# A change to a kernel

A Trainium2 kernel in raw Bass. Each change is traced through the code before it is run; then its result is given, and at the end why.

## The inputs

From the reference program:

~~~python
kernel_name = 'mk_gps_d2_gnn_r8_07d691'
~~~

The reference program's inputs, by name, type and shape:

~~~text
x: float32 [2000, 256]
src: int32 [64000]
dst: int32 [64000]
edge_attr_128: float32 [64000, 128]
edge_attr_16: float32 [64000, 16]
edge_attr_4: float32 [64000, 4]
edge_weight: float32 [64000]
L0_gnn_w1: float32 [256, 64]
L0_gnn_b1: float32 [64]
L0_gnn_kw1: float32 [128, 32]
L0_gnn_kb1: float32 [32]
L0_gnn_kw2: float32 [32, 4160]
L0_gnn_kb2: float32 [4160]
L0_gnn_w2: float32 [64, 256]
L0_gnn_b2: float32 [256]
L0_gnn_g_in: float32 [256]
L0_gnn_be_in: float32 [256]
L0_gnn_m_in: float32 [256]
L0_gnn_v_in: float32 [256]
L0_gnn_g_msg: float32 [64]
L0_gnn_be_msg: float32 [64]
L0_gnn_m_msg: float32 [64]
L0_gnn_v_msg: float32 [64]
L0_gnn_g_upd: float32 [64]
L0_gnn_be_upd: float32 [64]
L0_gnn_m_upd: float32 [64]
L0_gnn_v_upd: float32 [64]
L0_gnn_g_out: float32 [256]
L0_gnn_be_out: float32 [256]
L0_gnn_m_out: float32 [256]
L0_gnn_v_out: float32 [256]
L0_mix_w_qkv: float32 [256, 768]
L0_mix_b_qkv: float32 [768]
L0_mix_kln_g: float32 [32]
L0_mix_kln_b: float32 [32]
L0_mix_vln_g: float32 [32]
L0_mix_vln_b: float32 [32]
L0_mix_w1: float32 [256, 256]
L0_mix_b1: float32 [256]
L0_mix_w2: float32 [256, 256]
L0_mix_b2: float32 [256]
L0_ffn_weight: float32 [256, 256]
L0_ffn_bias: float32 [256]
L1_gnn_W_up0: float32 [64, 64]
L1_gnn_W_up1: float32 [64, 64]
L1_gnn_M1: float32 [16, 64]
L1_gnn_M2: float32 [64, 64]
L1_gnn_M3: float32 [64, 64]
L1_gnn_M4: float32 [64, 256]
L1_gnn_W_lin0: float32 [64, 64]
L1_gnn_W_lin1: float32 [64, 64]
L1_gnn_Wsc0: float32 [64, 64]
L1_gnn_Wsc1: float32 [64, 64]
L1_gnn_Wc0: float32 [64, 5]
L1_gnn_Wc1: float32 [64, 4]
L1_gnn_WB0: float32 [64, 64]
L1_gnn_WB1: float32 [64, 64]
L1_gnn_gamma0: float32 [64]
L1_gnn_beta0: float32 [64]
L1_gnn_gamma1: float32 [64]
L1_mix_Wqkv: float32 [1536, 256]
L1_mix_Wout: float32 [256, 512]
L1_mix_bout: float32 [256]
L1_ffn_attention_mask: float32 [8, 1, 1, 512]
L1_ffn_wr: float32 [256, 1]
L1_ffn_br: float32 [1]
L1_ffn_w1: float32 [256, 1024]
L1_ffn_b1: float32 [1024]
L1_ffn_w2: float32 [1024, 256]
L1_ffn_b2: float32 [256]
~~~

## The kernel

This version passes the check below. Parts that the changes do not touch are left out, as marked.

~~~python
from contextlib import ExitStack
import concourse.bass as bass
from concourse import mybir
F32 = mybir.dt.float32
I32 = mybir.dt.int32
F32R = mybir.dt.float32r
BF16 = mybir.dt.bfloat16
ALU = mybir.AluOpType
ACT = mybir.ActivationFunctionType
AX = mybir.AxisListType
P = 128
N, D, E = 2000, 256, 64000
# ... lines 13 to 15 left out
ET = E // P
WIN = 8
NW = N + WIN
H = 64
KH = 32
GR = 5
QT = ET // 4
QB = 5
NB = QT // QB
XT_ = QT + 2
CH = H + 1 + KH
# ... lines 27 to 40 left out
NSLOT = 3
NCH = 500
# ... lines 43 to 45 left out
ARENA = 32256
# ... lines 47 to 51 left out
    def take(self, n):
        a = self.at
        self.at += n
        assert self.at <= self.end, (self.at, self.end)
        return self.tensor[:, a:a + n]
def build(nc, A, out):
    ctx = ExitStack()
    with ctx:
# ... lines 60 to 63 left out
        arena = sb("arena", ARENA)
# ... lines 65 to 76 left out
        W2S = sb("W2S", 16 * H)[:, :].rearrange("p (q j) -> p q j", q=16)
        wfT = sb("wfT", 512)[:, :].rearrange("p (k c) -> p k c", k=2)
        ps = ctx.enter_context(nc.psum_tensor("ps", [P, 8, 512], F32))
        sm = Area(small, 0, SMALL)
        ident = sm.take(P)
        iota8 = sm.take(WIN)
# ... lines 83 to 88 left out
        bns = sm.take(6)
        bnb = sm.take(6)
        bnt = sm.take(6)
# ... lines 92 to 98 stand in the diff
        bq = sm.take(2)
        b1c = sm.take(2)
        b2c = sm.take(2)
# ... lines 102 to 118 left out
        def rows(off):
            return arena[:, off:off + NT * D].rearrange("p (t d) -> p t d", d=D)
        def cols(off, k=2):
            return arena[:, off:off + k * NPAD].rearrange("p (k n) -> p k n", k=k)
        YT = cols(0)
        ROW = rows(4096)
        YROW = rows(8192)
        LT = cols(12288)
        H1T = LT
        MO = cols(4096)
        MT = arena[0:H, 16384:16384 + NPAD]
# ... lines 130 to 137 stand in the diff
        a1 = Area(arena, 28672, 32256)
        wkv = a1.take(1024).rearrange("p (k c) -> p k c", k=2)
        wqT = a1.take(512).rearrange("p (k c) -> p k c", k=2)
        w1m = a1.take(512).rearrange("p (k c) -> p k c", k=2)
        w1p = a1.take(512).rearrange("p (k c) -> p k c", k=2)
        w2m = a1.take(512).rearrange("p (k c) -> p k c", k=2)
        mask32 = a1.take(P)
# ... lines 145 to 151 stand in the diff
        gkv = r0.take(512)
        bkvr = r0.take(512)[0:1, :]
        bkv = r0.take(512)
        KVM = r0.take(2 * P).rearrange("p (g c) -> p g c", g=2)
        AM = r0.take(512).rearrange("p (g c) -> p g c", g=2)
        GM = r0.take(512).rearrange("p (g c) -> p g c", g=2)
        dr = arena[0:125, 0:512]
# ... lines 159 to 162 left out
        a2 = Area(arena, 20480, 20736)
        bu = a2.take(256).rearrange("p (k c) -> p k c", k=2)
        a2 = Area(arena, 23552, 26752)
# ... lines 166 to 173 left out
        woT = arena[:, 30848:31872].rearrange("p (k c) -> p k c", k=4)
        mask64 = arena[:, 31872:32000]
        VS1 = arena[:, 32000:32016].rearrange("p (u h) -> p u h", u=2)
        KVM1 = arena[:, 30336:30848].rearrange("p (g c) -> p g c", g=4)
        K1 = [ring[:, 6720:7232], arena[:, 29824:30336]]
# ... lines 179 to 181 left out
        acc1 = arena[:, 4096:4096 + NA * NPAD].rearrange("p (h n) -> p h n", h=NA)
        a3 = Area(arena, 4096 + NA * NPAD, 23552)
        G1 = a3.take(NSLOT * 4 * D).rearrange("p (g s c) -> p g s c", g=NSLOT, s=4)
        Q = a3.take(2 * 4 * 8 * H).rearrange("p (g s c) -> p g s c", g=2, s=4)
        EV = a3.take(2 * 9 * H).rearrange("p (g b c) -> p g b c", g=2, c=H)
        SS = a3.take(3 * 8 * 32).rearrange("p (o s k w) -> p o s k w", o=3, s=8, k=4)
        OH = a3.take(8 * WIN).rearrange("p (s w) -> p s w", s=8)
        a3b = Area(arena, 26752, 29824)
# ... lines 190 to 195 left out
        AR = arena[:, 18432:22528].rearrange("p (t b c) -> p t b c", b=4, c=64)
        BR = arena[:, 26752:30848].rearrange("p (t b c) -> p t b c", b=4, c=64)
        TMP = [arena[:, 22528 + 512 * i:23040 + 512 * i].rearrange("p (t c) -> p t c", c=64) for i in range(4)]
        BT = cols(12320)
        Y1 = cols(8192)
        OT = cols(18432)
        HT = cols(12320, 8)
        WB = arena[:, 28704:28704 + NPAD]
# ... lines 204 to 216 left out
        mtab = nc.dram_tensor("mtab", [NPAD, H], F32, kind="Internal").ap()
        utab = nc.dram_tensor("utab", [NPAD, D], F32, kind="Internal").ap()
        lod = nc.dram_tensor("lod", [ET], F32, kind="Internal").ap()
        S = {n: sem(n) for n in (
            "s_zero", "s_idx", "s_const", "s_x", "s_w0", "s_lod", "s_lo", "s_npass", "s_dve", "s_span",
# ... lines 222 to 228 stand in the diff
            "s_kvm1", "s_A1", "s_Am1", "s_G1", "s_Gm1",
            "s_y1", "s_y1e", "s_acc1", "s_mlp", "s_silu", "s_tpw", "s_prod", "s_seg1", "s_ev", "s_turn", "s_rmw1", "s_oh",
            "s_ar", "s_are", "s_b", "s_bt", "s_bte", "s_o", "s_oe", "s_nr", "s_nre", "s_nvar", "s_nstd",
# ... lines 232 to 234 left out
        gath = [sem(f"gath{k}") for k in range(4)]
# ... lines 236 to 240 left out
        def fills(n, of, slots):
            return len(range(n % slots, of, slots))
        turned = ps[:, 5, 0:32 * NA]
        pick = ident.rearrange("p (t k w) -> p k t w", t=4, k=4)
        def sums(t):
            return turned.rearrange("p (h w) -> p h w", h=NA)[:, :, WIN * t:WIN * t + WIN]
        def half_of(c):
            return slice(c % 2 * H, (c % 2 + 1) * H)
        def vload(eng):
            eng.wait_ge(S["s_npass"], 1)
            return eng.value_load(npassI[0:1, 0:1], min_val=1, max_val=N // WIN + 1)
        @block.sync
        def _(sp):
# ... lines 254 to 261 left out
            ld(ident, A["ident"], "s_const")
            ld(iota8, A["iota8"], "s_const")
            ld(bnv.rearrange("p v c -> p (v c)"), A["bnv"], "s_const")
            ld(ones, A["ones"], "s_const")
            ld(src[:, :], A["src_l"], "s_const")
# ... lines 267 to 273 stand in the diff
                           (wkv.rearrange("p k c -> p (k c)"), "wkv"), (wqT.rearrange("p k c -> p (k c)"), "wqT"),
                           (w1m.rearrange("p k c -> p (k c)"), "w1m"), (w1p.rearrange("p k c -> p (k c)"), "w1p"),
                           (w2m.rearrange("p k c -> p (k c)"), "w2m"), (W2S.rearrange("p q j -> p (q j)"), "W2S"),
                           (wfT.rearrange("p k c -> p (k c)"), "wfT")):
                ld(d_, A[n_], "s_w0")
# ... lines 279 to 283 left out
            sp.dma_start(LO[:, :], lod.rearrange("(a n) -> a n", a=1).broadcast_to([P, ET])).then_inc(S["s_lo"], 16)
# ... lines 285 to 288 left out
            with sp.Fori(0, npass) as j:
                for n in range(QT):
                    sp.wait_ge(S["s_e"], j * QT + max(n - 3, -1) + 2)
                    sp.dma_start(EA[:, n % 3, :], A["eaT"][:, n * 512:(n + 1) * 512]).then_inc(eal[n % 3], 16)
                for k in range(3):
                    sp.wait_ge(eal[k], (j + 1) * fills(k, QT, 3) * 16)
                    sp.sem_inc(S["s_step"], 1)
            sp.wait_ge(S["s_ue"], 4)
            for d_, n_ in ((wkv1.rearrange("p k c -> p (k c)"), "wkv1"), (wq1.rearrange("p k c -> p (k c)"), "wq1"),
                           (woT.rearrange("p k c -> p (k c)"), "woT"), (bu.rearrange("p k c -> p (k c)"), "bu"),
                           (m1, "m1"), (m2, "m2"), (m3, "m3"), (m4, "m4"), (mask64, "mask64")):
                ld(d_, A[n_], "s_w1")
            sp.wait_ge(S["s_o0"], 8)
            for d_, n_ in ((wl.rearrange("p k c -> p (k c)"), "wl"), (bdb.rearrange("p k c -> p (k c)"), "bdb"),
# ... lines 303 to 305 left out
                ld(d_, A[n_], "s_w4")
# ... lines 307 to 310 left out
            with sp.Fori(0, npass) as j:
                sp.wait_ge(S["s_mlp"], j * MLPS + 9)
                sp.sem_inc(S["s_step"], 1)
                with sp.Fori(0, RBS) as i:
                    for k in range(3):
                        sp.wait_ge(S["s_mlp"], j * MLPS + 9 * i + 3 * k + 1)
                        for h in range(2):
                            sp.dma_start(RBF[h * H:h * H + 16, k, :],
                                         A["rbf"][bass.ds((3 * i + k) * 32 + 16 * h, 16), :]).then_inc(rbl[k], 16)
                for k in range(3):
                    sp.wait_ge(rbl[k], (j + 1) * RBS * 32)
                    sp.sem_inc(S["s_step"], 1)
# ... lines 323 to 330 left out
        def _(pool):
            npass = vload(pool)
            pool.wait_ge(S["s_mtab"], 16)
            with pool.Fori(0, npass) as j:
                for n in range(QT):
                    pool.wait_ge(S["s_seg"], j * QT + max(n - 4, -1) + 2)
                    pool.sem_inc(S["s_step"], 1)
                    for k in range(4):
                        pool.indirect_dma_start(MR[:, n % 4, k, 0:H], None, mtab,
                                                bass.IndirectOffsetOnAxis(ap=src[:, 4 * n + k:4 * n + k + 1], axis=0)
                                                ).then_inc(gath[n % 4], 16)
            pool.wait_ge(S["s_utab"], 32)
            with pool.Fori(0, npass) as j:
                for n in range(NQ):
                    pool.wait_ge(S["s_prod"], j * NQ + n + 1)
                    pool.sem_inc(S["s_step"], 1)
                    for k in range(4):
# ... lines 348 to 351 left out
                        else:
                            pool.dma_start(G1[0:1, n % NSLOT, k, 0:H], mtab[0:1, :]).then_inc(g1l[n % NSLOT], 16)
        @block.scalar
        def _(act):
            def rows_and_std(v):
                if v:
                    for i in range(NT // 2):
                        act.wait_ge(rowT[v], i + 1)
                        act.activation(ROW[:, 2 * i:2 * i + 2, :].rearrange("p t d -> p (t d)"),
                                       ps[:, 4 + i % 4, :], ACT.Copy).then_inc(row[v], 1)
                act.wait_ge(lnvar[v], 1)
                act.activation(std, var, ACT.Sqrt).then_inc(lnstd[v], 1)
            def cols_out(v):
                for i in range(NT // 2):
                    c, k = divmod(i, 2)
                    act.wait_ge(colT[v], i + 1)
                    act.activation(YT[:, k, 512 * c:512 * c + 512], ps[:, i % 4, :], ACT.Copy).then_inc(col[v], 1)
# ... lines 369 to 374 left out
            for k in range(2):
                act.activation(LT[:, k, :], YT[:, k, :], ACT.Relu, bias=bnb[:, k:k + 1],
                               scale=bns[:, k:k + 1]).then_inc(S["s_lt"], 1)
            for c in range(4):
# ... lines 379 to 412 stand in the diff
                if k == 0:
                    act.wait_ge(S["s_con"], j * NB + max(b - 2, -1) + 2)
                act.activation(OU[:, b % 2, :, 32 * k:32 * k + 32].rearrange("p q (t w) -> p q t w", t=4),
                               ps[:, 2 + n % 2, :].rearrange("p (t q w) -> p q t w", t=4, q=16),
                               ACT.Copy).then_inc(S["s_oc"], 1)
            def contracted(j, b):
                act.wait_ge(S["s_con"], j * NB + b + 2)
                act.wait_ge(S["s_rmw"], (j * NB + max(b - 2, -1) + 1) * 20 + 1)
                act.activation(UB[:, b % 2, :], ps[:, 5, 0:160], ACT.Copy).then_inc(S["s_conc"], 1)
            def mix(j, n):
                t, k = divmod(n - MIX0, 4)
                if 0 <= t < NT and k == 0:
# ... lines 425 to 427 left out
                    act.activation(KC[:, t % 3, :, :].rearrange("p g c -> p (g c)"), ps[:, 6, :], ACT.Copy)
# ... lines 429 to 434 left out
                if n in H1AT:
                    i = H1AT.index(n)
                    c, o = divmod(i, 2)
# ... lines 438 to 440 left out
                    act.activation(H1T[:, o, 512 * c:512 * c + 512], ps[:, 6 + i % 2, :], ACT.Gelu,
                                   bias=bvec[:, o:o + 1]).then_inc(S["s_h1e"], 1)
                if n in MOAT:
                    i = MOAT.index(n)
                    c, o = divmod(i, 2)
                    act.wait_ge(S["s_mm"], j * 8 + i + 1)
                    act.activation(MO[:, o, 512 * c:512 * c + 512], ps[:, 6 + i % 2, :], ACT.Identity,
# ... lines 448 to 462 stand in the diff
                act.wait_ge(S["s_u"], c + 1)
                act.activation(U[half_of(c), NCH * c:NCH * (c + 1)], ps[half_of(c), c, 0:NCH], ACT.Relu,
                               bias=bnb[half_of(c), 3:4], scale=bns[half_of(c), 3:4]).then_inc(S["s_ue"], 1)
# ... lines 466 to 469 left out
            for i in range(NT // 2):
                act.wait_ge(S["s_up"], i + 1)
                act.activation(UPR[:, 2 * i:2 * i + 2, :].rearrange("p t d -> p (t d)"), ps[:, 4 + i % 4, :],
                               ACT.Copy).then_inc(S["s_upr"], 1)
# ... lines 474 to 477 left out
            def collect(j, n, par):
                act.wait_ge(S["s_seg1"], j * NQ + n + 3)
                act.wait_ge(S["s_turn"], j * (NQ + 1) + n + 1)
                sg = ps[:, 4, :].rearrange("p (b c) -> p b c", c=H)
                act.activation(EV[:, par, 0:4, :], sg[:, 0:4, :], ACT.Copy)
                act.activation(EV[:, par, 4:9:2, :], sg[:, 5:8, :], ACT.Copy)
                act.activation(EV[:, par, 5:8:2, :], sg[:, 4:5, :].broadcast_to([P, 2, H]), ACT.Copy).then_inc(S["s_ev"], 1)
# ... lines 485 to 489 left out
            def mix1(j, n):
                t, f = divmod(n, 7)
                c = j * NT + t
                if t < NT and f == 1:
                    act.wait_ge(S["s_k1"], c + 1)
                    act.wait_ge(S["s_kvt1"], j * NT + max(t - 1, 0) + 1)
                    act.activation(K1[t % 2], ps[:, 6, :], ACT.Copy)
# ... lines 497 to 510 left out
                if n == 7 * NT + 5:
                    act.wait_ge(S["s_A1"], j + 1)
                    for h in range(2):
                        v = act.activation(AM1[:, 2 * h:2 * h + 2, :].rearrange("p g c -> p (g c)"), ps[:, 6 + h, :],
                                           ACT.Copy)
                    v.then_inc(S["s_Am1"], 1)
                if n == 7 * NT + 8:
                    act.wait_ge(S["s_G1"], j + 1)
                    act.activation(GM1.rearrange("p g c -> p (g c)"), ps[:, 6, :], ACT.Copy).then_inc(S["s_Gm1"], 1)
            act.memzero(acc1[:, 3:NA, :]).then_inc(S["s_acc1"], 1)
            act.sem_inc(S["s_ev"], 2)
            act.sem_inc(S["s_v1n"], 1)
# ... lines 523 to 534 left out
            for i in range(NT // 2):
                act.wait_ge(S["s_ar"], i + 1)
                act.activation(AR[:, 2 * i:2 * i + 2, :, :].rearrange("p t b c -> p (t b c)"), ps[:, 4 + i % 4, :],
                               ACT.Copy).then_inc(S["s_are"], 1)
            def back(i):
                c, k = divmod(i, 2)
                act.wait_ge(S["s_bt"], i + 1)
                act.activation(BT[:, k, 512 * c:512 * c + 512], ps[:, i % 4, :], ACT.Copy).then_inc(S["s_bte"], 1)
            for i in range(4):
                back(i)
            for i in range(8):
                c, o = divmod(i, 2)
                act.wait_ge(S["s_y1"], i + 1)
                act.activation(Y1[:, o, 512 * c:512 * c + 512], ps[:, 4 + i % 4, :], ACT.Identity,
                               bias=boc[:, o:o + 1]).then_inc(S["s_y1e"], 1)
            for i in range(4, 8):
                back(i)
            for i in range(8):
                c, k = divmod(i, 2)
                act.wait_ge(S["s_o"], i + 1)
                act.activation(OT[:, k, 512 * c:512 * c + 512], ps[:, 4 + i % 4, :], ACT.Copy).then_inc(S["s_oe"], 1)
# ... lines 556 to 559 left out
            for c in range(4):
                act.wait_ge(S["s_wb"], c + 1)
                act.activation(WB[:, 512 * c:512 * c + 512], ps[:, 4 + c, :], ACT.Identity,
                               bias=brc[:, 0:1]).then_inc(S["s_wbe"], 1)
            for i in range(32):
                c, m = divmod(i, 8)
                act.wait_ge(S["s_hh"], i + 1)
                act.activation(HT[:, m, 512 * c:512 * c + 512], ps[:, i % 4, :], ACT.Gelu_apprx_tanh,
                               bias=fb1[:, m:m + 1]).then_inc(S["s_he"], 1)
        @block.tensor
        def _(pe):
            def to_rows(v):
                pe.wait_ge(xtd[v], 1)
                for i in range(NT // 2):
# ... lines 574 to 577 left out
                    for t in range(2):
                        for k in range(2):
                            tr = pe.transpose(ps[:, 4 + i % 4, t * D + k * P:t * D + (k + 1) * P],
                                              XT[:, k, (2 * i + t) * P:(2 * i + t + 1) * P], ident)
                    tr.then_inc(rowT[v], 1)
            def to_cols(v):
                for i in range(NT // 2):
                    c, k = divmod(i, 2)
# ... lines 586 to 588 left out
                    for t in range(4):
                        tr = pe.transpose(ps[:, i % 4, t * P:(t + 1) * P], YROW[:, 4 * c + t, k * P:(k + 1) * P], ident)
                    tr.then_inc(colT[v], 1)
# ... lines 592 to 594 left out
            pe.transpose(ps[0:1, 7, 0:125], span[0:125, 0:1], ident[0:125, 0:125]).then_inc(S["s_span"], 1)
            to_cols(0)
            for c in range(4):
                pe.wait_ge(S["s_lt"], 2)
                for k in range(2):
                    mm = pe.matmul(ps[0:H, c, :], w1g[:, k, :], LT[:, k, 512 * c:512 * c + 512],
                                   start=(k == 0), stop=(k == 1))
                mm.then_inc(S["s_msg"], 1)
            for i in range(2):
                pe.wait_ge(S["s_mt"], 2 * i + 2)
                for t in range(8):
                    n = 8 * i + t
                    tr = pe.transpose(ps[:, 4 + i, t * H:(t + 1) * H], MT[:, n * P:(n + 1) * P], ident[0:H, 0:H])
                tr.then_inc(S["s_mtr"], 1)
# ... lines 609 to 644 stand in the diff
                for t in range(4):
                    for h in range(2):
                        mm = pe.matmul(ps[h * H:(h + 1) * H, 2 + n % 2, t * P:(t + 1) * P], MR[:, n % 4, t, 0:H],
                                       RM[:, n % 2, t, 16 * h:16 * h + 16, :].rearrange("p q w -> p (q w)"),
                                       start=True, stop=True)
                mm.then_inc(S["s_seg"], 1)
# ... lines 651 to 657 stand in the diff
                    mm = pe.matmul(ps[q % 2 * H:(q % 2 + 1) * H, 5, 0:160], W2S[:, q, :], OU[:, b % 2, q, :],
                                   start=(q == 1), stop=(q >= 14))
                if part == 2:
                    mm.then_inc(S["s_con"], 1)
            def mix(j, n):
                t, k = divmod(n - MIX0, 4)
# ... lines 664 to 671 left out
                t, k = divmod(n - MIX0 - 6, 4)
# ... lines 673 to 698 left out
                if n in H1AT:
                    i = H1AT.index(n)
                    c, o = divmod(i, 2)
# ... lines 702 to 704 left out
                    elif i >= 2:
# ... lines 706 to 710 left out
                if n in MOAT:
                    i = MOAT.index(n)
                    c, o = divmod(i, 2)
# ... lines 714 to 717 left out
                    for g in range(2):
                        mm = pe.matmul(ps[:, 6 + i % 2, :], w2m[:, g, o * P:(o + 1) * P], H1T[:, g, 512 * c:512 * c + 512],
                                       start=(g == 0), stop=(g == 1))
# ... lines 721 to 738 stand in the diff
                pe.wait_ge(S["s_moe"], (j + 1) * 8)
            pe.wait_ge(S["s_base"], 1)
            for c in range(4):
                pe.matmul(ps[half_of(c), c, 0:NCH], idd, vacc[:, c * NCH:(c + 1) * NCH],
                          start=True, stop=True).then_inc(S["s_u"], 1)
            for i in range(8):
                c, o = divmod(i, 2)
# ... lines 746 to 748 left out
                pe.matmul(ps[:, 4 + i % 4, 0:NCH], w2g[half_of(c), o * P:(o + 1) * P], U[half_of(c), c * NCH:(c + 1) * NCH],
# ... lines 750 to 752 left out
            for i in range(8):
                c, o = divmod(i, 2)
# ... lines 755 to 777 left out
            pe.sem_inc(S["s_kvt1"], 1)
            pe.sem_inc(S["s_mlp"], 9)
            pe.sem_inc(S["s_turn"], 1)
            pe.sem_inc(S["s_seg1"], 2)
            def layer(j, o, layer_, par=0, rbn=0, after=True):
# ... lines 783 to 785 left out
                else:
                    w, x, k = ((m2, R1, H), (m3, R2, H))[layer_ - 1]
                if after:
                    pe.wait_ge(S["s_silu"], j * MLPS + 3 * o + layer_)
                pe.sem_inc(S["s_step"], 1)
                for h in range(2):
                    for g in range(2):
                        hs = slice(h * H, h * H + k)
                        mm = pe.matmul(ps[g * H:(g + 1) * H, h, 0:256], w[hs, 0:H], x[hs, g * 256:(g + 1) * 256],
                                       start=True, stop=True)
                mm.then_inc(S["s_mlp"], 1)
            def weights(j, n, quad, octet):
# ... lines 798 to 800 left out
                for a in range(2):
                    c = (2 * quad + a) * P
                    for h in range(2):
                        hs = slice(h * H, (h + 1) * H)
# ... lines 805 to 814 left out
            def turn(j, n, par):
                pe.wait_ge(S["s_ev"], j * NQ + n + 3)
                pe.wait_ge(S["s_rmw1"], j * 4 * (NQ + 2) + 4 * (n + 2) + 1)
                for m, (b, k) in enumerate(((7, 3), (5, 2), (4, 1), (0, 0), (2, 0))):
                    tr = pe.matmul(turned[:, 32 * m:32 * m + 32], EV[:, par, b:b + 2, :].rearrange("p b c -> p (b c)"),
                                   pick[:, k, :, :], start=True, stop=True)
                tr.then_inc(S["s_turn"], 1)
# ... lines 822 to 887 left out
            def back(i):
# ... lines 889 to 892 left out
                for t in range(4):
                    tr = pe.transpose(ps[:, i % 4, t * P:(t + 1) * P],
                                      BR[:, 4 * c + t, 2 * k:2 * k + 2, :].rearrange("p b c -> p (b c)"), ident)
                tr.then_inc(S["s_bt"], 1)
# ... lines 897 to 930 left out
            for i in range(4):
                pe.wait_ge(S["s_wbe"], 4)
                for t in range(4):
                    tr = pe.transpose(ps[:, 4 + i, t * P:(t + 1) * P], WB[:, (4 * i + t) * P:(4 * i + t + 1) * P], ident)
                tr.then_inc(S["s_wct"], 1)
            for i in range(32):
                c, m = divmod(i, 8)
# ... lines 938 to 953 left out
        def _(dve):
            links = [0]
            def link(ins):
                links[0] += 1
                ins.then_inc(S["s_dve"], 1)
                dve.wait_ge(S["s_dve"], links[0])
            def layer_norm(v):
                for t in range(NT):
                    if v:
                        dve.wait_ge(row[v], t // 2 + 1)
                    ins = dve.bn_stats(st[:, t, :], ROW[:, t, :])
                link(ins)
                for t in range(NT):
                    ins = dve.bn_aggr(mv[:, t, :], st[:, t, :])
                link(ins)
# ... lines 969 to 971 left out
                for t in range(NT):
                    dve.tensor_scalar(YROW[:, t, :], ROW[:, t, :], mv[:, t, 0:1], rs[:, t:t + 1],
                                      ALU.subtract, ALU.mult).then_inc(lny[v], 1)
# ... lines 975 to 978 left out
            dve.memset(baseI[:, :], 0)
            dve.wait_ge(S["s_idx"], 32)
# ... lines 981 to 987 stand in the diff
            link(dve.tensor_tensor(cnt3[0:125, 0, 0:4], lohi[0:125, 4:8], lohi[0:125, 0:4], ALU.subtract))
            dve.tensor_reduce(span[0:125, 0:1], cnt3[0:125, 0, 0:4], AX.X, ALU.max).then_inc(S["s_span"], 1)
# ... lines 990 to 998 left out
            link(dve.tensor_tensor(bns, bns, bnv[:, 0, :], ALU.mult))
            link(dve.tensor_tensor(bnb, bnv[:, 4, :], bnv[:, 2, :], ALU.subtract))
            link(dve.tensor_tensor(bnb, bnb, bns, ALU.mult))
# ... lines 1002 to 1008 left out
            def centre(w, g, c):
# ... lines 1010 to 1012 left out
                link(dve.tensor_scalar(m, m, 1.0 / c, None, ALU.mult))
                link(dve.tensor_tensor(wv, wv, m.unsqueeze(2).broadcast_to([w.shape[0], g, c]), ALU.subtract))
# ... lines 1015 to 1018 left out
            dve.sem_inc(S["s_wc"], 1)
# ... lines 1020 to 1033 left out
            def next_windows(done):
                dve.tensor_scalar(base[:, :], base[:, :], float(WIN), float(N), ALU.add,
                                  ALU.min).then_inc(S["s_oh"], 1)
# ... lines 1037 to 1048 stand in the diff
                    dve.wait_ge(S["s_oh"], c + 1)
# ... lines 1050 to 1063 stand in the diff
                    v = vacc[:, bass.ds(first[k % 4], WIN)]
                    dve.wait_ge(S["s_rmw"], (j * NB + b) * 20 + k + 1)
                    dve.tensor_tensor(v, v, UB[:, b % 2, WIN * k:WIN * k + WIN], ALU.add).then_inc(S["s_rmw"], 1)
                def mix(n):
                    t, k = divmod(n - MIX0, 4)
# ... lines 1069 to 1072 left out
                    if 0 <= t < NT and k == 1:
# ... lines 1074 to 1076 left out
                        dve.tensor_scalar(vs, vs, 1.0 / 32, EPS, ALU.mult, ALU.add).then_inc(S["s_mx"], 1)
                    if 0 <= t < NT and k == 3:
# ... lines 1079 to 1081 left out
                        dve.tensor_tensor(kc, kc, vs.unsqueeze(2).broadcast_to([P, 16, 32]), ALU.mult).then_inc(S["s_mx"], 1)
                        dve.wait_ge(S["s_mx"], c + 4)
                        dve.tensor_tensor(kc, kc, gkv.rearrange("p (g c) -> p g c", c=32), ALU.mult).then_inc(S["s_mx"], 1)
                        dve.wait_ge(S["s_mx"], c + 5)
                        dve.tensor_tensor(kc, kc, bkv.rearrange("p (g c) -> p g c", c=32), ALU.add).then_inc(S["s_mx"], 1)
                    if n == AAT - 1:
                        dve.wait_ge(S["s_kvt"], j * NT + NT)
                        dve.tensor_tensor(KVM, ps[:, 7, 0:256].rearrange("p (g c) -> p g c", g=2),
                                          mask32.unsqueeze(1).broadcast_to([P, 2, P]), ALU.mult).then_inc(S["s_kvm"], 1)
# ... lines 1091 to 1093 left out
                    if n == AAT + 3:
                        dve.wait_ge(S["s_G"], j + 1)
                        dve.tensor_tensor(GM.rearrange("p g c -> p (g c)"), ps[:, 7, :], w1p.rearrange("p g c -> p (g c)"),
# ... lines 1097 to 1104 stand in the diff
                    b, k = divmod(n - 11, QB)
                    if 0 <= b < NB:
                        first = window_starts(20 * b + 4 * k, 4)
# ... lines 1108 to 1115 left out
            for i in range(8):
                c, o = divmod(i, 2)
                dve.wait_ge(S["s_mo"], i + 1)
                xc = XT[:, o, NCH * c:NCH * (c + 1)]
                dve.scalar_tensor_tensor(xc, ps[:, 4 + i % 4, 0:NCH], bns[:, 4 + o:5 + o], xc, ALU.mult,
                                         ALU.add).then_inc(S["s_o0"], 1)
            dve.wait_ge(S["s_o0"], 8)
            dve.sem_inc(xtd[1], 1)
            layer_norm(1)
            for i in range(8):
                c, o = divmod(i, 2)
                dve.wait_ge(S["s_mo"], 8 + i + 1)
                xc = XT[:, o, 512 * c:512 * c + 512]
                ins = dve.scalar_tensor_tensor(xc, ps[:, 4 + i % 4, :], bfc[:, o:o + 1], xc, ALU.add, ALU.add)
                ins.then_inc(S["s_ff"], 1)
            dve.wait_ge(S["s_ff"], 8)
            dve.sem_inc(xtd[2], 1)
# ... lines 1133 to 1136 left out
            dve.sem_inc(S["s_wc"], 1)
            link(dve.tensor_scalar(m4[:, 192:256], m4[:, 192:256], 3.0 ** -0.5, None, ALU.mult))
# ... lines 1139 to 1143 left out
            dve.sem_inc(S["s_prod"], 3)
            dve.sem_inc(S["s_rmw1"], 1)
            with dve.Fori(0, npass) as j:
                per = 4 + 2 * NO
                b0 = npass * (2 + 2 * NB)
# ... lines 1149 to 1151 left out
                def select(t0, o, slot, step):
                    c = b0 + j * per + 1 + 2 * o
                    if step == 0:
                        dve.tensor_tensor(OH, iota8.unsqueeze(1).broadcast_to([P, 8, WIN]),
                                          dloc[:, bass.ds(t0, 8)].unsqueeze(2).broadcast_to([P, 8, WIN]),
                                          ALU.is_equal).then_inc(S["s_oh"], 1)
                    else:
                        dve.wait_ge(S["s_oh"], c + 1)
                        dve.tensor_tensor(SS[:, slot, :, :, :], OH.unsqueeze(2).broadcast_to([P, 8, 4, WIN]),
                                          shv[:, bass.ds(t0, 8), :].unsqueeze(3).broadcast_to([P, 8, 4, WIN]),
                                          ALU.mult).then_inc(S["s_oh"], 1)
                def add1(n, t, first):
                    if t == 0:
                        dve.wait_ge(S["s_turn"], j * (NQ + 1) + n + 3)
                    a = acc1[:, :, bass.ds(first[t], WIN)]
                    dve.wait_ge(S["s_rmw1"], j * 4 * (NQ + 2) + 4 * (n + 2) + t + 1)
                    dve.tensor_tensor(a, a, sums(t), ALU.add).then_inc(S["s_rmw1"], 1)
                def products(par, slot, part):
# ... lines 1170 to 1180 left out
                def mix1(n):
                    t, f = divmod(n, 7)
                    c = j * NT + t
                    if t < NT and f == 4:
                        dve.wait_ge(S["s_v1q"], c + 1)
                        vs = VS1.rearrange("p u h -> p (u h)")
                        dve.tensor_scalar(vs, vs, 1.0 / 64, EPS, ALU.mult, ALU.add).then_inc(S["s_v1s"], 1)
                        dve.wait_ge(S["s_v1s"], c + 1)
                        dve.tensor_tensor(VS1[:, 0, :], VS1[:, 0, :], VS1[:, 1, :], ALU.mult).then_inc(S["s_vnf"], 1)
# ... lines 1190 to 1192 left out
                    if n == 7 * NT + 3:
                        dve.wait_ge(S["s_kvt1"], (j + 1) * NT + 1)
                        dve.tensor_tensor(KVM1, ps[:, 7, :].rearrange("p (g c) -> p g c", g=4),
                                          mask64.unsqueeze(1).broadcast_to([P, 4, P]), ALU.mult).then_inc(S["s_kvm1"], 1)
                for n in range(NQ):
# ... lines 1198 to 1201 left out
                    for part in range(3):
                        ins = products(n % 2, n % NSLOT, part)
                    ins.then_inc(S["s_prod"], 1)
# ... lines 1205 to 1221 left out
            for h in range(2):
                A_ = AR[:, h * NT // 2:(h + 1) * NT // 2, :, :]
                B_ = BR[:, h * NT // 2:(h + 1) * NT // 2, :, :]
# ... lines 1225 to 1247 left out
                for x in range(3):
                    ins = dve.tensor_tensor(B_[:, :, 1 + x, :], A_[:, :, 1 + x, :], t2, ALU.mult)
                ins.then_inc(S["s_b"], 1)
# ... lines 1251 to 1254 left out
            for k in range(2):
                for c in range(4):
                    ins = dve.bn_stats(sto[:, k, c, :], OT[:, k, c * NCH:(c + 1) * NCH])
            link(ins)
            for k in range(2):
                ins = dve.bn_aggr(mvo[:, k, :], sto[:, k, :, :].rearrange("p c s -> p (c s)"))
# ... lines 1261 to 1274 left out
            for c in range(4):
                for k in range(2):
                    xc = XT[:, k, 512 * c:512 * c + 512]
                    ins = dve.scalar_tensor_tensor(xc, OT[:, k, 512 * c:512 * c + 512], osc[:, k:k + 1], xc, ALU.mult,
                                                   ALU.add)
                links[0] += 1
                ins.then_inc(S["s_dve"], 1)
            for c in range(4):
                dve.wait_ge(S["s_dve"], links[0] - 3 + c)
                for k in range(2):
                    xc = XT[:, k, 512 * c:512 * c + 512]
                    ins = dve.tensor_scalar(xc, xc, obi[:, k:k + 1], None, ALU.add)
                ins.then_inc(xtd[3], 1)
# ... lines 1288 to 1306 left out
            link(dve.tensor_tensor(mw, mw, wcol, ALU.mult))
            for t in range(NT):
# ... lines 1309 to 1311 left out
                link(dve.scalar_tensor_tensor(o, o, mw[:, t:t + 1], ROW[:, t, :], ALU.mult, ALU.add))
                dve.tensor_tensor(o, o, YROW[:, t, :], ALU.add).then_inc(S["s_out"], 1)
def kernel(**inputs):
# ... lines 1315 to 1317 left out
    I = {k: np.asarray(v) for k, v in inputs.items()}
# ... lines 1319 to 1332 left out
    A = {}
# ... lines 1334 to 1346 left out
    A["ident"] = np.eye(128, dtype=np.float32)
    A["iota8"] = np.tile(np.arange(WIN, dtype=np.float32), (128, 1))
# ... lines 1349 to 1365 left out
    z2 = np.zeros((128, 2), np.float32)
    vec.append(np.concatenate([z2, colv(twice(g("b1"))), z2[:, :1], colv(g("b2")[perm])], 1))
# ... lines 1368 to 1374 stand in the diff
    kb2 = g("kb2").reshape(H + 1, H)
    A["W2S"] = np.ascontiguousarray(kw2[:, 1:, :].reshape(2, 16, H, H).transpose(0, 3, 1, 2).reshape(128, 16 * H))
    A["wV"] = np.concatenate([kb2[1:].T, kb2[:1], kw2[:, 0, :]], 0)
# ... lines 1378 to 1441 left out
~~~

## The check

Each version is built for the chip and then run in the instruction-level simulator with its race detector on. The run must end, and the outputs must be finite and agree with the reference within bounds. A version can fail by a data race, a semaphore race, a deadlock, NaN or inf, wrong values, a read of memory that it has not written, or a refusal by the build. The simulator fills memory that was never written with NaN and refuses most reads of bytes that still belong to an earlier tile.

## Change 1, to the kernel above

~~~diff
--- before.py
+++ after.py
@@ -92,7 +92,6 @@
         ones = sm.take(P)
         w1g = sm.take(2 * H).rearrange("p (k h) -> p k h", k=2)
         kw1 = sm.take(KH)
-        kb1c = sm.take(1)
         idd = sm.take(H)
         w2g = sm.take(D)
         wV = sm.take(H)
@@ -130,8 +129,7 @@
         EA = arena[:, 8192:9728].rearrange("p (g e) -> p g e", g=3)
         KC = arena[:, 9728:11264].rearrange("p (b g c) -> p b g c", b=3, c=32)
         SQ = arena[:, 11264:11776]
-        RT = arena[:, 11776:12032].rearrange("p (g e) -> p g e", g=2)
-        AF = arena[:, 12032:12032 + 2 * CH].rearrange("p (g c) -> p g c", g=2)
+        PRE = arena[:, 11776:12032].rearrange("p (g e) -> p g e", g=2)
         OU = arena[:, 18432:23552].rearrange("p (b q e) -> p b q e", b=2, q=16)
         RM = arena[:, 23552:25600].rearrange("p (b t q w) -> p b t q w", b=2, t=4, q=KH)
         MROW = arena[:, 26624:26624 + NT * H].rearrange("p (t h) -> p t h", h=H)
@@ -145,7 +143,8 @@
         VS = a1.take(NT * 16)
         r0 = Area(ring, 0, RING)
         MR = r0.take(4 * 4 * CH).rearrange("p (g t c) -> p g t c", g=4, t=4)
-        SW = r0.take(2 * 20 * 32).rearrange("p (b t w) -> p b t w", b=2, t=20)
+        SW = r0.take(2 * 20 * WIN).rearrange("p (b t w) -> p b t w", b=2, t=20)
+        kb1t = r0.take(P)
         AFT = r0.take(2 * 160).rearrange("p (b e) -> p b e", b=2)
         UB = r0.take(2 * 160).rearrange("p (b e) -> p b e", b=2)
         U = arena[:, 18432:18432 + NPAD]
@@ -222,7 +221,7 @@
             "s_bnvar", "s_bnstd", "s_bn", "s_lt", "s_msg", "s_mt", "s_mtr", "s_mrow", "s_mtab",
             "s_wc", "s_kv", "s_kvc", "s_mx", "s_vstd", "s_kvt", "s_kvm", "s_A", "s_Am",
             "s_G", "s_Gm", "s_bv", "s_bvm", "s_h1", "s_h1e", "s_mm", "s_moe", "s_mo",
-            "s_e", "s_relu", "s_tr", "s_rc", "s_mask", "s_seg", "s_oc", "s_aff", "s_ae", "s_con", "s_conc",
+            "s_e", "s_pre", "s_rc", "s_mask", "s_seg", "s_oc", "s_aff", "s_ae", "s_con", "s_conc",
             "s_rmw", "s_step", "s_base",
             "s_u", "s_ue", "s_o0", "s_w1", "s_ff", "s_up", "s_upr", "s_utab", "s_w4", "s_fw1",
             "s_k1", "s_k1q", "s_v1", "s_v1q", "s_v1s", "s_v1std", "s_rk1", "s_v1n", "s_kvt1", "s_vnf",
@@ -267,7 +266,7 @@
             ld(ewt[:, :], A["ew"], "s_const")
             ld(mask32, A["mask32"], "s_const")
             ld(w1g.rearrange("p k h -> p (k h)"), A["w1g"], "s_const")
-            for d_, n_ in ((kw1, "kw1"), (kb1c, "kb1c"), (idd, "idd"), (w2g, "w2g"), (wV[0:CH, :], "wV"),
+            for d_, n_ in ((kw1, "kw1"), (kb1t, "kb1t"), (idd, "idd"), (w2g, "w2g"), (wV[0:CH, :], "wV"),
                            (bq, "bq"), (b1c, "b1c"), (b2c, "b2c"), (bfc, "bfc"), (boc, "boc"),
                            (l1v.rearrange("p v c -> p (v c)"), "l1v"), (brc, "brc"), (fb1, "fb1"), (wr, "wr"),
                            (bkvr, "bkvr"), (gkv, "gkv"), (bkv, "bkv"),
@@ -379,34 +378,22 @@
                 act.wait_ge(S["s_msg"], c + 1)
                 act.activation(MT[:, 512 * c:512 * c + 512], ps[0:H, c, :], ACT.Relu, bias=bnb[0:H, 2:3],
                                scale=bns[0:H, 2:3]).then_inc(S["s_mt"], 1)
-            act.sem_inc(S["s_relu"], 1)
             act.sem_inc(S["s_rc"], 1)
             act.sem_inc(S["s_oc"], 1)
             act.sem_inc(S["s_ae"], 1)
             act.sem_inc(S["s_conc"], 1)
             act.wait_ge(S["s_w0"], 16 * NLOAD["s_w0"])
             npass = vload(act)
-            def relu(j, n):
-                act.wait_ge(S["s_e"], j * QT + n + 2)
-                act.wait_ge(S["s_tr"], j * QT + max(n - 2, -1) + 2)
-                act.activation(RT[:, n % 2, :], ps[:, 0, 0:P], ACT.Relu, bias=kb1c[:, 0:1]).then_inc(S["s_relu"], 1)
             def edges(j, n):
-                act.wait_ge(S["s_tr"], j * QT + n + 2)
+                act.wait_ge(S["s_pre"], j * QT + n + 2)
                 act.wait_ge(S["s_seg"], j * QT + max(n - 4, -1) + 2)
-                act.activation(MR[:, n % 4, :, H + 1:], ps[:, 1, 0:P].rearrange("p (t q) -> p t q", t=4),
-                               ACT.Copy).then_inc(S["s_rc"], 1)
-            def affine(j, n):
-                act.wait_ge(S["s_aff"], j * XT_ + n + 2)
-                ins = None
-                if n < QT:
-                    ins = act.activation(AF[:, n % 2, :], ps[:, 4, 0:CH], ACT.Copy)
-                if n >= 2:
-                    b, k = divmod(n - 2, QB)
-                    if k == 0:
-                        act.wait_ge(S["s_con"], j * NB + max(b - 2, -1) + 2)
-                    ins = act.activation(AFT[0:CH, b % 2, 32 * k:32 * k + 32].rearrange("p (t w) -> p t w", t=4),
-                                         ps[0:CH, 4, P:2 * P].rearrange("p (t w) -> p t w", t=4)[:, :, 0:WIN], ACT.Copy)
-                ins.then_inc(S["s_ae"], 1)
+                act.activation(MR[:, n % 4, :, H + 1:], PRE[:, n % 2, :].rearrange("p (t q) -> p t q", t=4),
+                               ACT.Relu).then_inc(S["s_rc"], 1)
+            def affine(j, b):
+                act.wait_ge(S["s_aff"], j * NB + b + 2)
+                act.wait_ge(S["s_con"], j * NB + max(b - 2, -1) + 2)
+                act.activation(AFT[0:CH, b % 2, :], ps[0:CH, 4, 160 * (b % 2):160 * (b % 2) + 160],
+                               ACT.Copy).then_inc(S["s_ae"], 1)
             def outer(j, n):
                 b, k = divmod(n, QB)
                 act.wait_ge(S["s_seg"], j * QT + n + 2)
@@ -448,15 +435,13 @@
                                    bias=b2c[:, o:o + 1]).then_inc(S["s_moe"], 1)
             with act.Fori(0, npass) as j:
                 for n in range(-3, QT + 7):
+                    if 0 <= n + 2 < QT:
+                        edges(j, n + 2)
                     mix(j, n)
-                    if n + 3 < QT:
-                        relu(j, n + 3)
-                    if 0 <= n < QT + 2:
-                        affine(j, n)
+                    if 0 < n <= QT and n % QB == 0:
+                        affine(j, n // QB - 1)
                     if n >= 10 and n % QB == 0:
                         contracted(j, n // QB - 2)
-                    if 0 <= n + 2 < QT:
-                        edges(j, n + 2)
                     if 0 <= n < QT:
                         outer(j, n)
             for c in range(4):
@@ -609,36 +594,29 @@
             pe.wait_ge(S["s_w0"], 16 * NLOAD["s_w0"])
             pe.wait_ge(S["s_mrow"], 2)
             pe.sem_inc(S["s_e"], 1)
-            pe.sem_inc(S["s_tr"], 1)
             pe.sem_inc(S["s_seg"], 1)
             pe.sem_inc(S["s_aff"], 1)
             pe.sem_inc(S["s_con"], 1)
             npass = vload(pe)
             def edge_net(j, n):
                 pe.wait_ge(eal[n % 3], (j * fills(n, QT, 3) + n // 3 + 1) * 16)
-                pe.wait_ge(S["s_relu"], j * QT + n + 1)
+                pe.wait_ge(S["s_pre"], j * QT + max(n - 2, -1) + 2)
                 for t in range(4):
-                    mm = pe.matmul(ps[32 * t:32 * t + 32, 0, 0:P], kw1, EA[:, n % 3, t * P:(t + 1) * P],
+                    mm = pe.matmul(ps[:, n % 2, 32 * t:32 * t + 32], EA[:, n % 3, t * P:(t + 1) * P], kw1,
                                    start=True, stop=True)
                 mm.then_inc(S["s_e"], 1)
-            def edge_rows(j, n):
-                pe.wait_ge(S["s_relu"], j * QT + n + 2)
-                pe.wait_ge(S["s_rc"], j * QT + n + 1)
-                pe.wait_ge(S["s_mask"], j * QT + n + 1)
-                pe.transpose(ps[:, 1, 0:P], RT[:, n % 2, :], ident).then_inc(S["s_tr"], 1)
-            def affine(j, n, part):
-                if part == 0:
-                    pe.wait_ge(S["s_ae"], j * XT_ + n + 1)
-                    if n >= 2:
-                        tr = pe.transpose(ps[0:CH, 4, P:2 * P], AF[:, n % 2, :], ident)
-                        if n >= QT:
-                            tr.then_inc(S["s_aff"], 1)
-                elif n < QT:
-                    pe.wait_ge(S["s_mask"], j * QT + n + 2)
-                    pe.wait_ge(gath[n % 4], (j * fills(n, QT, 4) + n // 4 + 1) * 64)
-                    for t in range(4):
-                        mm = pe.matmul(ps[32 * t:32 * t + 32, 4, 0:CH], SW[:, n // QB % 2, n % QB * 4 + t, :],
-                                       MR[:, n % 4, t, :], start=True, stop=True)
+            def affine(j, n):
+                b, k = divmod(n, QB)
+                pe.wait_ge(S["s_mask"], j * QT + n + 2)
+                pe.wait_ge(S["s_rc"], j * QT + n + 2)
+                pe.wait_ge(gath[n % 4], (j * fills(n, QT, 4) + n // 4 + 1) * 64)
+                if k == 0:
+                    pe.wait_ge(S["s_ae"], j * NB + max(b - 2, -1) + 2)
+                for t in range(4):
+                    c = 160 * (b % 2) + 32 * k + WIN * t
+                    mm = pe.matmul(ps[0:CH, 4, c:c + WIN], MR[:, n % 4, t, :], SW[:, b % 2, 4 * k + t, :],
+                                   start=True, stop=True)
+                if k == QB - 1:
                     mm.then_inc(S["s_aff"], 1)
             def outer(j, n):
                 pe.wait_ge(S["s_oc"], j * QT + max(n - 2, -1) + 2)
@@ -651,7 +629,7 @@
             def contract(j, b, part):
                 if part == 0:
                     pe.wait_ge(S["s_oc"], j * QT + b * QB + QB + 1)
-                    pe.wait_ge(S["s_ae"], j * XT_ + b * QB + QB + 3)
+                    pe.wait_ge(S["s_ae"], j * NB + b + 2)
                     pe.wait_ge(S["s_conc"], j * NB + b + 1)
                     pe.matmul(ps[0:H, 5, 0:160], wV[0:CH, :], AFT[0:CH, b % 2, :], start=True, stop=False)
                 for q in range(16)[(0, 6, 12)[part]:(6, 12, 16)[part]]:
@@ -721,18 +699,14 @@
                     mm.then_inc(S["s_mm"], 1)
             with pe.Fori(0, npass) as j:
                 for n in range(-3, QT + 6):
-                    if 0 <= n < QT + 2:
-                        affine(j, n, 0)
                     mix(j, n)
                     if n + 3 < QT:
                         edge_net(j, n + 3)
-                    if 0 <= n < QT + 2:
-                        affine(j, n, 1)
+                    if 0 <= n < QT:
+                        affine(j, n)
                     b, k = divmod(n - 8, QB)
                     if 0 <= b < NB and k < 3:
                         contract(j, b, k)
-                    if 0 <= n + 2 < QT:
-                        edge_rows(j, n + 2)
                     if 0 <= n < QT:
                         outer(j, n)
                 pe.wait_ge(S["s_conc"], (j + 1) * NB + 1)
@@ -981,7 +955,6 @@
             dve.tensor_copy(dstF[:, :], dstI)
             link(dve.tensor_copy(dr, drI))
             dve.memset(MR[:, :, :, H:H + 1], 1.0)
-            dve.memset(SW, 0.0)
             drv = dr.rearrange("p (q e) -> p q e", q=4)
             dve.tensor_reduce(lohi[0:125, 0:4], drv, AX.X, ALU.min)
             link(dve.tensor_reduce(lohi[0:125, 4:8], drv, AX.X, ALU.max))
@@ -1037,12 +1010,13 @@
                 dve.wait_ge(S["s_oh"], done)
             dve.sem_inc(S["s_rmw"], 1)
             dve.sem_inc(S["s_mask"], 1)
+            dve.sem_inc(S["s_pre"], 1)
             with dve.Fori(0, npass) as j:
                 per = 2 + 2 * NB
                 windows(j * per + 1)
                 def select(b):
                     c = j * per + 1 + 2 * b
-                    o = SW[:, b % 2, :, 0:WIN]
+                    o = SW[:, b % 2, :, :]
                     dve.tensor_tensor(o, iota8.unsqueeze(1).broadcast_to([P, 20, WIN]),
                                       dloc[:, 20 * b:20 * b + 20].unsqueeze(2).broadcast_to([P, 20, WIN]),
                                       ALU.is_equal).then_inc(S["s_oh"], 1)
@@ -1050,14 +1024,21 @@
                     dve.tensor_tensor(o, o, ewt[:, 20 * b:20 * b + 20].unsqueeze(2).broadcast_to([P, 20, WIN]),
                                       ALU.mult).then_inc(S["s_oh"], 1)
                     dve.wait_ge(S["s_oh"], c + 2)
+                def pre(n):
+                    dve.wait_ge(S["s_e"], j * QT + n + 2)
+                    dve.wait_ge(S["s_rc"], j * QT + max(n - 2, -1) + 2)
+                    dve.wait_ge(S["s_mask"], j * QT + max(n - 2, -1) + 2)
+                    dve.tensor_tensor(PRE[:, n % 2, :], ps[:, n % 2, 0:P], kb1t, ALU.add).then_inc(S["s_pre"], 1)
                 def masks(n):
                     b, k = divmod(n, QB)
-                    dve.wait_ge(S["s_rc"], j * QT + n + 2)
+                    dve.wait_ge(S["s_pre"], j * QT + n + 2)
                     dve.wait_ge(S["s_seg"], j * QT + max(n - 2, -1) + 2)
-                    dve.tensor_tensor(RM[:, n % 2, :, :, :],
-                                      ps[:, 1, 0:P].rearrange("p (t q) -> p t q", t=4).unsqueeze(3).broadcast_to([P, 4, KH, WIN]),
-                                      SW[:, b % 2, 4 * k:4 * k + 4, 0:WIN].unsqueeze(2).broadcast_to([P, 4, KH, WIN]),
-                                      ALU.mult).then_inc(S["s_mask"], 1)
+                    for t in range(4):
+                        ins = dve.scalar_tensor_tensor(RM[:, n % 2, t, :, :],
+                                                       PRE[:, n % 2, KH * t:KH * t + KH].unsqueeze(2).broadcast_to([P, KH, WIN]),
+                                                       0.0, SW[:, b % 2, 4 * k + t, :].unsqueeze(1).broadcast_to([P, KH, WIN]),
+                                                       ALU.max, ALU.mult)
+                    ins.then_inc(S["s_mask"], 1)
                 def add(b, k, first):
                     if k == 0:
                         dve.wait_ge(S["s_conc"], j * NB + b + 2)
@@ -1097,8 +1078,10 @@
                                           ALU.add).then_inc(S["s_Gm"], 1)
                         dve.wait_ge(S["s_bv"], j + 1)
                         dve.tensor_tensor(bvec, ps[:, 6, 0:2], b1c, ALU.add).then_inc(S["s_bvm"], 1)
-                for n in range(-1, QT + 15):
-                    if n + 1 < QT:
+                for n in range(-2, QT + 15):
+                    if n + 2 < QT:
+                        pre(n + 2)
+                    if 0 <= n + 1 < QT:
                         if (n + 1) % QB == 0:
                             select((n + 1) // QB)
                         masks(n + 1)
@@ -1368,7 +1351,7 @@
     A["bnv"] = np.concatenate(vec, 1)
     A["w1g"] = kt(g("w1")[perm])
     A["kw1"] = g("kw1")
-    A["kb1c"] = np.tile(g("kb1"), 4)[:, None]
+    A["kb1t"] = np.tile(g("kb1"), (128, 4))
     A["idd"] = np.tile(np.eye(H, dtype=np.float32), (2, 1))
     A["w2g"] = np.tile(g("w2")[:, perm], (2, 1))
     kw2 = g("kw2").reshape(KH, H + 1, H)
~~~

### Trace

1. Hunks in order.
 - `kb1c` (1 column of `small`) goes; `idd` and later names shift by one.
 - `RT`/`AF` become `PRE`, arena 11776:12032, 2 slots of 128.
 - `SW` shrinks from 1280 to 320 columns, `kb1t` takes 128, and later `r0` names shift down 832.
 - `s_relu`, `s_tr` go; `s_pre` comes.
 - The `s_w0` load of `kb1c` becomes `kb1t`.
 - ACT: `relu` is removed, `edges` reads `PRE` with Relu, and `affine` runs once per block b, copying half of bank 4 to `AFT`.
 - ACT loop: `edges` moves before `mix`.
 - PE: `edge_net` swaps operands and alternates banks 0/1; `edge_rows` is removed; `affine` writes `ps[0:CH, 4, ...]` directly, and `contract` waits on `s_ae` per block.
 - DVE: `memset(SW)` is removed, `pre` is added, `masks` becomes four instructions, and the loop starts at -2.
 - Host: `kb1t` is `np.tile(kb1, (128, 4))`.

2. Shapes in `edge_net`. `EA[:, n % 3, t*P:(t+1)*P]` is stationary [128,128], `kw1` is moving [128,32], and the output is [128,32] at columns 32t. Each matmul has start=True and nothing accumulates, so cleared bits harm nothing. `kb1t` repeats the 32 biases four times, matching (t q). Math and shapes hold.

3. Who writes `kb1t` before `pre(0)` reads it? `pre(0)` waits for `s_e` >= 2, which needs `edge_net(0)`, and PE has passed `pe.wait_ge(S["s_w0"], 16 * NLOAD["s_w0"])`. The number of loads is unchanged. That chain covers the new read.

4. Space in the ring: MR 1552, SW to 1872, kb1t to 2000, AFT to 2320, UB to 2640, then gkv, bkvr and bkv to 4176, KVM 4432, AM 4944, GM 5456. It was 832 larger. Early aliases of the ring in left-out lines cannot be seen. `SW` no longer has padding, and `select` writes all 8 columns of each row, so the dropped memset leaves no unwritten byte.

5. `s_pre` counts. It starts at 1 and is n+2 after `pre(n)` in pass 0. `edge_net(0)` and `(1)` wait for 1, `edge_net(2)` for 2 (`pre(0)` has read bank 0), and `edge_net(124)` for 124 (`pre(122)`). Pass 1, n=0 waits for 126, the value after `pre(124)`. Banks 0 and 1 are handed over properly: PE writes one while DVE reads the other.

6. `PRE` slots. `pre(n)` waits for `s_rc` and `s_mask` of n-2, i.e. ACT `edges(n-2)` and DVE `masks(n-2)`. `masks(n)` waits for `s_pre` of n, so the same-engine read-after-write has its semaphore. `edges(n)` waits for it too. No gap there.

7. `masks`: `scalar_tensor_tensor` gives max(PRE,0)*SW on [128,32,8]. Both SBUF inputs start at partition 0. Only the fourth increments `s_mask`; VectorE is a strict FIFO and the same idiom serves the kernel's `products`. The output bytes RM[n%2] are released by `s_seg` of n-2. The broadcast of SW over q matches the layout (q w).

8. `SW` reuse. `select(b)` is issued in iteration 5b-1, after `masks(5b-1)` waited for `s_seg` of 5b-3. PE issues `affine(5b-6)` before `outer(5b-3)`, and matmuls complete in program order, so the readers of block b-2 are finished.

9. `MR`. `edges(n)` waits for `s_seg` of n-4; `affine(n)` waits for `s_rc`, `s_mask` and the gather at 64 per fill. All 97 columns are written, including the 1.0 column. The old PE `affine` took `s_rc` through `s_mask`; the new one names it.

10. Deadlock walk. PE -3 issues `edge_net(0)`, -2 `edge_net(1)`, -1 `edge_net(2)` needing `pre(0)`. DVE -2 does `pre(0)`; -1 does `pre(1)`, `select(0)`, `masks(0)`; 0 does `pre(2)` needing `edges(0)`, issued at ACT -2. Middle: DVE 5b+11 runs `add(b,0)` needing `contracted(b)`, at ACT 5b+10, needing `contract(b,2)` at PE 5b+10, needing masks up to 5b+10, from DVE 5b+9. Last: block 24 contracts at PE 128..130, inside QT+6=131; ACT takes it at 130. No cycle among printed waits; the left-out `mix` waits cannot be closed.

11. New PE `affine` geometry. Lhs [128,97], rhs [128,8], output partitions 0..96 of bank 4 at 160*(b%2)+32k+8t. Highest end is 160+128+24+8=320, inside 512. The transposed product lands directly in AFT's order. `s_aff` after block b is b+2, and ACT waits for b+2. The values agree.

12. Bank 4 under two engines. ACT `affine(b)` reads `ps[0:CH, 4, 160 * (b % 2):...]`. Does anything keep PE off bank 4 meanwhile? PE for block b+1 waits, at k==0, only for `s_ae` at max(b+1-2,-1)+2 = b+1, which means ACT finished block b-1, not b. Block 0: `s_aff` reaches 2 after `affine(4)`, and ACT reads columns 0:160 in its iteration 5. PE `affine(5)` waits for `s_ae` >= 1, true from the start, and writes columns 160:192.

13. Could another wait of PE `affine(5)` cover it? `s_rc` for 5 comes from `edges(5)`, ACT iteration 3, before that read. `s_mask` for 5 depends on `s_pre` and `s_seg` of 3. `outer(5)` needs `s_oc` of 3, and `outer(6)` needs `s_oc` of 4, from ACT iteration 4. Only `outer(7)`, needing ACT `outer(5)`, follows the read. So PE `affine(5)`, `(6)` and `(7)` are unordered against ACT's read of the same bank, quadrants 0 to 3.

14. Disjoint column halves do not excuse this. The Trainium skill's PSUM page says two engines on one bank and quadrant at once raise PSUM_COLLISION even at disjoint columns, and that guards must go by bank. The old code waited for `s_ae` of n-1 before each write to bank 4; that exclusivity is gone. The unordered pair recurs for blocks 0 to 23 in every pass.

15. Weighing. Values, shapes, counts and SBUF hazards close. The one fault is bank 4: ACT's read of block b against PE's write of block b+1, reached first at n=5 of the first pass. The forecast is a reported PSUM bank conflict, uncertain only in whether the detector judges by bank or by bytes.

Verdict before the run: it fails with a data race (chance of passing: 27 in 100).

### Result

The version failed with a data race.

~~~text
PsumBankConflict: PSUM bank conflict (core 0): Activation READ(ps) and the earlier PE WRITE(ps) both use PSUM bank 4, partitions 0-31, and nothing orders them: the earlier instruction is PE instruction #160 and engine Activation is only synchronized with PE instructions through #152.
Prior Instruction I-9391 :  PE Matmult out=[dt.float32@ps_set+2232:[[4096, 97], [1, 8]]] in=[dt.float32@ring_set+1736:[[7744, 128], [1, 8]], dt.float32@ring_set+679:[[7744, 128], [1, 97]]] start_tensor_calc=True stop_tensor_calc=True tile_size=(128, 128) tile_position=(0, 0) 
Current Instruction I-4938 : ACT Activation wait:S[s_con]>=R[Activation_tmp_4890] out=[dt.float32@ring_set+2000:[[7744, 97], [1, 160]]] in=[dt.float32@ps_set+2048:[[4096, 97], [1, 160]], 0, 1, 0] func=ActivationFunctionType.Copy  update:S[s_ae]++1
~~~

## Trying a fix

Step 12 found it. Activation reads columns 0:160 for block 0; PE's offset 2232 is bank column 184, `affine(5)`, t = 3. One bank, unordered. With all eight banks taken, block b's first write must wait for `s_ae` of block b-1, count `j * NB + b + 1`.

~~~diff
--- before.py
+++ after.py
@@ -612,5 +612,5 @@
                 pe.wait_ge(gath[n % 4], (j * fills(n, QT, 4) + n // 4 + 1) * 64)
                 if k == 0:
-                    pe.wait_ge(S["s_ae"], j * NB + max(b - 2, -1) + 2)
+                    pe.wait_ge(S["s_ae"], j * NB + b + 1)
                 for t in range(4):
                     c = 160 * (b % 2) + 32 * k + WIN * t
~~~

Block 0 of each pass waits for all earlier copies, and later blocks for the copy just before them. PE `affine(5b+5)` then waits for ACT iteration 5b+5, whose `edges(5b+7)` needs only `edge_net(5b+7)` from PE iteration 5b+4; PE's own `mix` comes first. No printed wait closes a cycle. The remaining risk is a left-out `mix` wait or bank handover that likely leaned on the old per-step `s_ae` lockstep. Chance of passing: 84 in 100.

The patched version passed the check.

The pass bears out the added wait and exposes no second fault in the simulator; the patched version was not run on a chip. The patch cures the fault. It gives up the overlap of filling one half while the other is copied, so the halves stay but no longer allow that. The forecast's `edges(5b+7)` "needs only" is false: `edges` also waits for `s_seg`, met by PE iteration 5b+3. The `mix` risk was a guess at left-out lines.

## Why change 1 failed

The Trainium skill's PSUM page gives the rule: two engines may not use one bank and quadrant at the same time, even at disjoint columns, so semaphores must order them. Before the change, PE waited for `j * XT_ + n + 1` on `s_ae` ahead of each step's writes to bank 4, which put ACT's previous copy first. A chip could be harmed where the read and the write overlap in time: the page reports PSUM_COLLISION and wrong data in colliding reads.

The trace in hindsight. Steps 12 to 14 decided it, and they hold on a recount of the printed waits; for `affine(6)` and `affine(7)` in step 13, a left-out wait of `mix` could still order the pair. In step 1, "half of bank 4" is inexact: each half is 160 of the bank's 512 columns. The range of blocks 0 to 23 is right too, because block 0 of the next pass waits for all NB copies even under the failing line.

The result settles step 15's doubt: the checker judges by bank, not bytes. The patched version keeps `PRE`, `masks` and the smaller ring, so its pass settles for the simulator the open points of step 4, on left-out ring aliases, and of step 10, on left-out `mix` waits.

To carry over. When a PSUM area is split into two halves to loosen a wait, check that the halves lie in different banks or in different 32-partition quadrants; if they share a bank and a quadrant, one engine's access to one half must still be ordered against another engine's access to the other half.
